# A change to a kernel

A Trainium2 kernel in raw Bass. Each change is traced through the code before it is run; then its result is given, and at the end why.

## The inputs

From the reference program:

~~~python
kernel_name = 'mk_gnn_resnorm_d4_gnn_r8_e485f1'
~~~

The reference program's inputs, by name, type and shape:

~~~text
x: float32 [12500, 128]
src: int32 [212500]
dst: int32 [212500]
edge_attr_128: float32 [212500, 128]
edge_weight: float32 [212500]
L0_gnn_W_self: float32 [128, 128]
L0_gnn_b_self: float32 [128]
L0_gnn_W_neigh: float32 [128, 128]
L0_gnn_b_neigh: float32 [128]
L0_gnn_scale: float32 [256]
L0_gnn_offset: float32 [256]
L1_gnn_W1_0: float32 [128, 32]
L1_gnn_b1_0: float32 [32]
L1_gnn_g1_0: float32 [32]
L1_gnn_be1_0: float32 [32]
L1_gnn_W2_0: float32 [32, 128]
L1_gnn_b2_0: float32 [128]
L1_gnn_g2_0: float32 [128]
L1_gnn_be2_0: float32 [128]
L1_gnn_W1_1: float32 [128, 32]
L1_gnn_b1_1: float32 [32]
L1_gnn_g1_1: float32 [32]
L1_gnn_be1_1: float32 [32]
L1_gnn_W2_1: float32 [32, 128]
L1_gnn_b2_1: float32 [128]
L1_gnn_g2_1: float32 [128]
L1_gnn_be2_1: float32 [128]
L2_gnn_W: float32 [384, 128]
L2_gnn_b: float32 [128]
L2_gnn_gamma: float32 [128]
L2_gnn_beta: float32 [128]
L3_gnn_kernel: float32 [128, 128]
L3_gnn_kernel_attention: float32 [256, 1]
~~~

## The kernel

This version passes the check below. Parts that the changes do not touch are left out, as marked.

~~~python
from contextlib import ExitStack
import numpy as np
import concourse.bass as bass
from concourse import mybir
ALU = mybir.AluOpType
ACT = mybir.ActivationFunctionType
F32 = mybir.dt.float32
BF16 = mybir.dt.bfloat16
F16 = mybir.dt.float16
I32 = mybir.dt.int32
U16 = mybir.dt.uint16
ONLY_DVE = (mybir.EngineType.DVE,)
ONLY_PE = (mybir.EngineType.PE,)
P = 128
BANK = 512
class RankSems:
    def __init__(self, sem, row_in):
        self.hi, self.given, self.plain = sem("rank_hi"), sem("rank_given"), sem("rank_plain")
        self.made, self.rows, self.stored = sem("rank_made"), sem("rank_rows"), sem("rank_stored")
# ... lines 20 to 34 left out
        self.done, self.stored = sem("self_done"), sem("self_stored")
# ... lines 36 to 41 left out
class SumSems:
    def __init__(self, sem, lo, own):
        self.lo = lo
        self.oht, self.smm, self.staged, self.hot = sem("z_oht"), sem("z_smm"), sem("z_staged"), sem("z_hot")
        self.pst, self.oh, self.mm, self.acc = own["pst"], own["oh"], own["mm"], own["acc"]
        self.own, self.ownc = sem("z_own"), [sem("z_ownc0"), sem("z_ownc1")]
class PassSems:
    def __init__(self, nth, first, own, got, got0):
# ... lines 50 to 55 left out
        self.acc = own["acc"]
# ... lines 57 to 88 left out
        self.done, self.half, self.batched = nth * steps, nth * (steps // 2) * 16, nth * batches
        self.add, self.var, self.std, self.rdy, self.ch = own["add"], own["var"], own["std"], own["rdy"], own["ch"]
# ... lines 91 to 98 left out
        self.sums = sem("gin_sums")
# ... lines 100 to 110 left out
def wait(eng, sem, value):
    if not isinstance(value, int) or value > 0:
        eng.wait_ge(sem, value)
class Chain:
    def __init__(self, eng, sem):
        self.eng, self.sem, self.base, self.n = eng, sem, 0, 0
# ... lines 117 to 121 left out
    def sync(self):
        wait(self.eng, self.sem, self.base + self.n)
# ... lines 124 to 126 left out
def gnn_program(nc, t, out):
    x, src, dst = t["x"], t["src"], t["dst"]
    edge_attr, edge_weight = t["edge_attr_128"], t["edge_weight"]
    N, D = x.shape
    E = src.shape[0]
    H = t["L1_gnn_W1_0"].shape[1]
    NB = -(-N // P)
# ... lines 134 to 140 left out
    G = 4
    RING = 8
    BODY = G * RING
    TILES = -(-((E + NB * (P - 1)) // P) // BODY) * BODY
    GROUPS = TILES // G
# ... lines 146 to 149 left out
    HROW = D + 2
    ACCW = 132
# ... lines 152 to 185 left out
    with ctx:
# ... lines 187 to 227 left out
        acc = big[:, 0:NB * ACCW]
        side = big[:, NB * ACCW:2 * NB * ACCW]
        p_all = side[:, 0:NP]
        z_all = side[:, 0:NB * H]
        y_all = acc[:, 0:NP]
        acc_t = acc[:, 0:SPANS * SPAN]
# ... lines 234 to 275 left out
        ps = ctx.enter_context(nc.psum_tensor("ps", [P, 8, BANK], F32))
# ... lines 277 to 299 left out
        earlier = take((CG * P,), BF16)
# ... lines 301 to 305 left out
        take = carver(acc, 0)
# ... lines 307 to 315 left out
        junk_x = acc[:, NP:NP + P // 2 + SG * LOOK // 2].bitcast(BF16)
        x_all = acc[:, 0:NP].rearrange("p (b f) -> p b f", f=D)
# ... lines 318 to 375 left out
        rows = take((RING * G * HROW,))
        pst = take((RING, G, FA))
        onehot = take((4, G, P))
# ... lines 379 to 410 left out
        acc_b = acc[:, 0:NP].rearrange("p (b f) -> p b f", f=D)
        x3 = side[:, 0:NP].rearrange("p (b f) -> p b f", f=D)
        sums4 = acc.rearrange("p (b f) -> p b f", f=ACCW)
# ... lines 414 to 435 left out
        ranks = RankSems(sem, lo_in)
        order = ScatterSems(sem)
        own = SelfSems(sem)
        pairs = PairSems(sem)
        s_pay = [sem(f"s_pay{k}") for k in range(3)]
        got = [sem(f"got{h}") for h in range(RING)]
        attr_in_sems = [sem(f"attr_in{h}") for h in range(4)]
        simple = {k: sem(f"sum_{k}") for k in ("zero", "pst", "oh", "mm", "acc")}
        names = ("pst", "oh", "mm", "acc", "oht")
        KEY_ROWS = [16 * len(range(k, SGROUPS + 1, 4)) for k in range(4)]
        per_pass = ITERS * G * 16
        per_lo = GROUPS // 4 * 16
        per_sum = QUADS // 4 * 16
        p0 = PassSems(0, 0, simple, got, 0)
        sums = SumSems(sem, lo_in, simple)
        p3 = MlpSems({"zero": simple["zero"]} | {k: sem(f"p3_{k}") for k in names + ("tr", "trc", "hmm", "var", "std", "hch", "hid", "msg")},
                     got, [per_pass] * RING, lo_in, [n + 2 * per_sum for n in KEY_ROWS], attr_in_sems)
        p4 = AttentionSems({"zero": simple["zero"]} | {k: sem(f"p4_{k}") for k in names + ("smm", "sc", "exp")},
                           got, [2 * per_pass] * RING, lo_in, [n + 2 * per_sum + per_lo for n in KEY_ROWS])
        n0 = FirstNodeSems(sem)
        BATCH = [(0, 1)] + [(s, s + 2) for s in range(1, NSTEPS - 1, 2)] + [(NSTEPS - 1, NSTEPS)]
        BATCH_OF = [b for b, (first, last) in enumerate(BATCH) for s in range(first, last)]
        SHARE = {2: [2] * NSTEPS, 3: [3] * NSTEPS, 4: [0] * (NSTEPS - 1) + [4]}
        X1_IN = [(NSTEPS - k + 2) // 3 * 16 for k in range(3)]
        nodes = {k: sem(f"node_{k}") for k in ("add", "var", "std", "rdy", "ch", "nrm", "xnew", "st", "tab0", "tab1",
                                               "ptr", "ptrc", "pmm", "pev", "tr")}
        n2, n3, n4 = (NodeSems(nodes, nth, NSTEPS, len(BATCH)) for nth in range(3))
        gin = GinSems(sem)
        edges_a_v = edges_a.rearrange("(t p) f -> p t f", p=P)
        attr_v = edge_attr[0:EC * P, :].rearrange("(p t) f -> p t f", p=P)
        PAY = (0, 64, 448, TILES)
        ATTR_TOTAL = SGROUPS // 2 * 16 * SG
        FILLED = 16 * ((TILES - COLS) // FILL_A)
        TAIL = SGROUPS
        PREP_AT, BIAS_AT, OWN_AT, OWN_GAP, FOLD_AT = 26, 30, 40, 8, 154
        assert OWN_AT + OWN_GAP * (NSTEPS - 1) < FOLD_AT - 2
        LIST_AT, CMP_AT = 50, 74
        ACT_HOT, LATE = 2, 3
        BATCHES = QB // 4
        assert BATCHES * 4 == QB and BATCHES + 6 <= NSTEPS + 2
        def look_bank(q):
            return ps[:, (2, 3, 6, 7)[q % 4], :]
        def unread(q, j):
            w = (j % CG + 1) * P
            if j < CG - 1:
                at = (0, P, 3 * P, 6 * P)[j]
                return asked[:, q % 2, at:at + w]
            region, at = {4: (junk_w, 0), 9: (junk_w, 5 * P), 6: (junk_w, 10 * P), 8: (junk_s, 0), 7: (junk_s, 4 * P), 5: (junk_x, 0)}[j]
            return region[:, at:at + w]
        def columns_in(l, k, u):
            return u * 2 + (GROUPS + l * (QUADS // 4 + 1) + k // 4 + 1)
        def hots_of_act(l, k, u):
            return u * (4 * ACT_HOT) + (l * (QUADS // 4) + k // 4) * (2 * ACT_HOT) + 2 * (k % 4) + 2
        def turn_bank(i):
            return bank_slot((i - 3) % 2)[:, 2 * BANK:3 * BANK]
        def got_rows(b):
            return got_side[:, b, :] if b < SIDE_B else got_work[:, b - SIDE_B, :]
        def blocks_of(table, s):
            return table[bass.ds(s * (BSTEP * P), BSTEP * P), :].rearrange("(b p) f -> p b f", p=P)
        def laps(eng, first, last, step):
            with eng.Fori(first, last) as i:
                for k in range(RING):
                    step(i * RING + k, k, i)
        def run_steps(eng, steps, unroll, lag, step):
            first = max(1, -(-lag // unroll))
            for s in range(first * unroll):
                step(s, s % unroll, s // unroll)
            with eng.Fori(first, steps // unroll) as i:
                for k in range(unroll):
                    step(i * unroll + k, k, i)
            for s in range(steps, steps + lag):
                step(s, s % unroll, s // unroll)
# ... lines 508 to 522 stand in the diff
            return (k - lag) % unroll, u + (k - lag) // unroll
        def load_blocks(eng_type, blk, g, tiles=G):
            _, v = nc.values_load_multi_w_load_instructions(
                blk[0:1, bass.ds(g * tiles, tiles)], eng_type, min_val=0, max_val=NB - 1,
                skip_runtime_bounds_check_because="each tile belongs to one of the NB blocks")
            return v
        def hidden_bank(k):
            return ps[:, (2, 3, 6, 7)[k % 4], :]
        y_bank = ps[:, 4:6, :].rearrange("p a b -> p (a b)")[:, 0:BSTEP * D]
        turned_bank = ps[:, 6:8, :].rearrange("p a b -> p (a b)")[:, 0:BSTEP * D]
        def bank_slot(k):
            return ps[:, 4 * k:4 * k + 4, :].rearrange("p a b -> p (a b)")
        block = ctx.enter_context(nc.Block())
        weight_loads = [
            (raw[:, 0, :], t["L0_gnn_W_self"]), (raw[:, 1, :], t["L0_gnn_W_neigh"]),
            (raw[:, 2, :], t["L3_gnn_kernel"]), (kaug[:, 0:D], t["L3_gnn_kernel"]),
            (ka[:, 0:1], t["L3_gnn_kernel_attention"][0:P, :]), (ka[:, 1:2], t["L3_gnn_kernel_attention"][P:2 * P, :]),
            (raw_bias[:, 0:D], t["L0_gnn_b_self"].partition_broadcast(P)),
            (raw_bias[:, D:2 * D], t["L0_gnn_b_neigh"].partition_broadcast(P)),
            (scale0[:, :], t["L0_gnn_scale"].partition_broadcast(P)),
            (raw_offs, t["L0_gnn_offset"].partition_broadcast(P)),
            (wc[:, :, :], t["L2_gnn_W"].rearrange("(k p) f -> p k f", p=P)),
            (b2c[:, :], t["L2_gnn_b"].partition_broadcast(P)),
            (gamma2[:, :], t["L2_gnn_gamma"].partition_broadcast(P)),
            (beta2[:, :], t["L2_gnn_beta"].partition_broadcast(P)),
        ]
        for l in range(2):
            weight_loads += [(w1[l][:, :], t[f"L1_gnn_W1_{l}"]), (w2[l][:, :], t[f"L1_gnn_W2_{l}"])]
            for c, v in enumerate(("b1", "g1", "be1")):
                weight_loads.append((col_h[l][:, c:c + 1], t[f"L1_gnn_{v}_{l}"].rearrange("(f o) -> f o", o=1)))
            for c, v in enumerate(("b2", "g2", "be2")):
                weight_loads.append((col_d[l][:, c:c + 1], t[f"L1_gnn_{v}_{l}"].rearrange("(f o) -> f o", o=1)))
        PREP = 9
        WIN = 16 * len(weight_loads)
        def x1_in(sp):
            for s in range(NSTEPS):
                wait(sp, n2.add, s - 2)
                sp.dma_start(xin[:, s % 3], blocks_of(x1_tab, s)).then_inc(n0.xl[s % 3], 16)
                if s >= 5:
                    table_out(sp, n2, s - 5)
            for s in range(NSTEPS - 5, NSTEPS):
                table_out(sp, n2, s)
        def table_out(sp, n, s):
            if n is n2:
                tab, row = q_tab, tabrow[:, s % 2, 0:BSTEP * D].rearrange("p (b f) -> p b f", f=D)
            else:
                tab, row = h_tab, tabrow[:, s % 2].rearrange("p (b f) -> p b f", f=HROW)
            sp.wait_ge(n.pev, n.done + s + 1)
            sp.dma_start(blocks_of(tab, s), row).then_inc(n.tab[s % 2], 16)
        def result_out(sp):
            for s in range(NSTEPS):
                sp.wait_ge(n4.nrm, n4.done + s + 1)
                row, at = s * BSTEP * P, s * BSTEP
                if s < NSTEPS - 1:
                    sp.dma_start(blocks_of(out, s), x3[:, at:at + BSTEP, :]).then_inc(n4.st, 16)
                else:
                    sp.wait_ge(n4.xnew, 2 * NSTEPS + 1)
                    full, part = N // P - at, N % P
                    sp.dma_start(out[row:row + full * P, :].rearrange("(b p) f -> p b f", p=P), x3[:, at:at + full, :]).then_inc(n4.st, 16)
                    sp.dma_start(out[row + full * P:N, :], x3[0:part, at + full, :]).then_inc(n4.st, 16)
        @block.sync
        def _(sp):
            sp.wait_ge(s_init, 1)
            for view, arr, there in ((key_i[0], src, s_srcin), (key_i[1], dst, s_dstin), (wt, edge_weight, s_keyin)):
                sp.dma_start(view[:, 0:EC], arr[0:EC * P].rearrange("(p t) -> p t", p=P)).then_inc(there, 16)
                sp.dma_start(view[0:ETAIL, EC:COLS],
                             arr[EC * P:E].rearrange("(p o) -> p o", o=1)).then_inc(there, 16)
            for dst_ap, src_ap in weight_loads:
                sp.dma_start(dst_ap, src_ap).then_inc(s_win, 16)
            sp.wait_ge(s_const, FILL)
            for c in range(COLS, TILES, FILL_A):
                sp.dma_start(edges_a_v[:, c:c + FILL_A, :], fill_a).then_inc(s_fill, 16)
            sp.wait_ge(ranks.stored, 32)
# ... lines 596 to 614 left out
            sp.wait_ge(p0.acc, TILES)
# ... lines 616 to 628 left out
            def edge_in(p, attrs):
                def step(s, k, u):
                    if attrs:
                        wait(sp, p.tr, s - 3)
                        sp.dma_start(attr[:, k % 4], edges_a_v[:, bass.ds(s * G, G), 0:D]).then_inc(p.attr[k % 4], 16)
                    wait(sp, p.oht, s - 3)
                    sp.dma_start(lo_bc[:, k % 4, :], lo_rows[bass.ds(s * (G * P), G * P)].partition_broadcast(P)).then_inc(p.lo[k % 4], 16)
                run_steps(sp, GROUPS, RING, 0, step)
            def pair_in(l):
                def step(s, k, u):
                    wait(sp, sums.oht, s + (l * QUADS - 3))
                    sp.dma_start(pair_bc[:, k % 4, :], pair_lo[bass.ds(s * (4 * P), 4 * P)].partition_broadcast(P)).then_inc(sums.lo[k % 4], 16)
                run_steps(sp, QUADS, RING, 0, step)
# ... lines 642 to 653 left out
            sp.wait_ge(sums.acc, TILES + 2 * PAIR_GROUPS)
# ... lines 655 to 665 left out
        def _(pool):
# ... lines 667 to 742 left out
            gathers(p0, x, D, pay_a_i, p0.mm, 0, rows)
# ... lines 744 to 754 left out
            gathers(p3, q_tab, D, pay_a_i, p3.hmm, 0, rows)
            pool.wait_ge(p3.acc, TILES)
            pool.memset(tabrow, 1.0).then_inc(p4.zero, 1)
            for s in range(NSTEPS):
                pool.wait_ge(n3.nrm, n3.done + s + 1)
                pool.wait_ge(n3.xnew, n3.done + s + 1)
                pool.memset(acc[:, s * BSTEP * D:(s + 1) * BSTEP * D if s < NSTEPS - 1 else NB * ACCW], 0.0).then_inc(p4.zero, 1)
            for k in range(2):
                pool.wait_ge(n3.tab[k], n3.half + NSTEPS // 2 * 16)
            gathers(p4, h_tab, HROW, pay_a_i, p4.mm, 0, rows)
        @block.scalar
        def _(act):
# ... lines 767 to 774 left out
            for n in range(2):
# ... lines 776 to 778 left out
                act.activation(to[:, 0:full, :], of[:, 0:full, :], ACT.Copy).then_inc(o.rows, 1)
                act.activation(to[0:part, full, :], of[0:part, full, :], ACT.Copy).then_inc(o.rows, 1)
            act.wait_ge(o.rows, 4)
# ... lines 782 to 869 left out
            def message_out(l):
                def columns(first, k):
                    act.activation(pair_at[:, k * 4:k * 4 + 16], pair_dst[:, bass.ds(first * 4, 16)], ACT.Copy).then_inc(sums.pst, 1)
                def step(s, k, u):
                    act.wait_ge(sums.smm, s + (l * QUADS + 1))
                    wait(act, sums.mm, s + (GROUPS + l * QUADS - 3))
                    act.activation(pair_msg[:, k % 4, :], ps[:, k % 4, 0:4 * H3], ACT.Copy).then_inc(sums.staged, 1)
                    if k % 4 == 2:
                        wait(act, sums.oh, s + (GROUPS + l * QUADS - 2))
                        columns(s + 2, (k + 2) % RING)
                    if k % 4 < ACT_HOT:
                        hot = pair_hot[:, k % 4, 3, :]
                        done = hots_of_act(l, k, u)
                        if k % 4 == 0:
                            act.wait_ge(sums.pst, columns_in(l, k, u))
                        act.activation(hot, iota_s[:, :], ACT.Abs, scale=-1.0, bias=pair_at[:, k * 4 + 3:k * 4 + 4]).then_inc(sums.hot, 1)
                        act.wait_ge(sums.hot, done - 1)
                        act.activation(hot, hot, ACT.Relu, scale=-1.0, bias=pair_one).then_inc(sums.hot, 1)
# ... lines 888 to 891 left out
                run_steps(act, QUADS, RING, 0, step)
# ... lines 893 to 946 left out
            def gin_act(l):
# ... lines 948 to 964 left out
                if l == 0:
# ... lines 966 to 968 left out
                    run_steps(act, NSTEPS, 2, 0, zout)
# ... lines 970 to 996 left out
            run_steps(act, GROUPS, RING, 4, mlp)
# ... lines 998 to 1003 left out
            run_steps(act, GROUPS, RING, 0, expo)
            last_act()
        @block.tensor
        def _(pe):
# ... lines 1008 to 1017 left out
            for m_ in range(HBATCHES):
                pe.wait_ge(o.hot, m_ + 1)
                if m_ == 0:
                    pe.wait_ge(o.rows, 4)
# ... lines 1022 to 1086 left out
            def sum_step(s, k, u):
                g, (kk, gu) = s - 1, back(k, u, 1, RING)
                if live(g, GROUPS):
                    pe.wait_ge(p0.oh, g + 1)
                    pe.wait_ge(got[kk], gu * (16 * G) + 16 * G)
                    wait(pe, p0.acc, (g - 3) * G)
                    for j in range(G):
                        at = (kk * G + j) * D
                        m = pe.matmul(ps[:, kk % 4, j * D:(j + 1) * D], lhsT=onehot[:, kk % 4, j], rhs=rows[:, at:at + D], start=True, stop=True)
# ... lines 1096 to 1108 left out
            laps(pe, 1, 6, sum_step)
# ... lines 1110 to 1141 left out
            laps(pe, NEXT // RING, GROUPS // RING, sum_step)
            group(GROUPS)
            pe.wait_ge(p0.acc, TILES)
            for i in range(-1, NSTEPS + 2):
                s, g = i + 1, i - 2
                if s < NSTEPS:
                    front = bank_slot(s % 2)
                    wait(pe, n0.relu, s - 1)
                    for j in range(BSTEP):
                        at = (s * BSTEP + j) * D
                        m = pe.transpose(front[:, j * D:(j + 1) * D], acc[:, at:at + D], ident[:, :])
# ... lines 1153 to 1192 left out
            def pair_sums(l):
                def step(s, k, u):
                    g, (kk, gu) = s - LATE, back(k, u, LATE, RING)
                    if live(s, QUADS):
                        bl = load_blocks(ONLY_PE, blk_row, s)
                        pe.wait_ge(sums.oht, s + (l * QUADS + 1))
                    if live(g, QUADS):
                        if not live(s, QUADS):
                            pe.wait_ge(sums.oh, g + (GROUPS + l * QUADS + 1))
                        if kk % 4 < ACT_HOT:
                            pe.wait_ge(sums.hot, hots_of_act(l, kk, gu))
                        else:
                            pe.wait_ge(sums.staged, g + (l * QUADS + 1))
                        if kk % QUADS_G == 0:
                            wait(pe, sums.acc, gu * 2 + (kk // QUADS_G + TILES + l * PAIR_GROUPS - 1))
                    for j in range(4):
                        if live(s, QUADS):
                            m = pe.matmul(ps[:, k % 4, j * H3:(j + 1) * H3], lhsT=pair_turn[:, k % 4, j * P:(j + 1) * P], rhs=z3_flat[:, bass.ds(bl[j] * H3, H3)], start=True, stop=True)
                            if j == 3:
                                m.then_inc(sums.smm, 1)
                        if live(g, QUADS):
                            m = pe.matmul(ps[0:H3, 4 + kk // QUADS_G, :], lhsT=pair_msg[:, kk % 4, j * H3:(j + 1) * H3], rhs=pair_hot[:, kk % 4, j, :],
                                          start=kk % QUADS_G == 0 and j == 0, stop=kk % QUADS_G == QUADS_G - 1 and j == 3)
                            if j == 3:
                                m.then_inc(sums.mm, 1)
                run_steps(pe, QUADS, RING, LATE, step)
# ... lines 1219 to 1258 left out
                        pe.wait_ge(n.ptrc, n.done + g + 1)
                        res = bank_slot(g % 2)
                        for j in range(BSTEP):
                            m = pe.matmul(res[:, j * 2 * D:j * 2 * D + HROW], lhsT=proj_t[:, g % 2, j * D:(j + 1) * D], rhs=kaug[:, :], start=True, stop=True)
                        m.then_inc(n.pmm, 1)
            def gin_pe(l):
                g = gin
                pe.wait_ge(sums.acc, TILES + (l + 1) * PAIR_GROUPS)
                for c in range(PCH):
                    for h in range(4):
                        at = h * PART + c * PW
                        m = pe.matmul(ps[:, c, 0:PW], lhsT=fold3[0:H3, h, :], rhs=acc_t[0:H3, at:at + PW], start=h == 0, stop=h == 3)
                    m.then_inc(g.tr, 1)
                pe.wait_ge(g.sums, l + 1)
                pe.matmul(ps[:, 7, 0:2], lhsT=fold[:, :], rhs=gin_cols[:, 0:2], start=True, stop=True).then_inc(g.fold, 1)
                pe.wait_ge(g.aff, 2 * l + 1)
                pe.matmul(ps[:, 7, 8:9], lhsT=w2r[l][0:H, :], rhs=gin_cols[0:H, 8:9], start=True, stop=True).then_inc(g.fold, 1)
                for i, (c, h) in enumerate(WIDE):
                    if (c, h) == (1, 0):
                        pe.wait_ge(g.hbn, l + 1)
                    if c >= 2:
                        pe.wait_ge(g.ev, l * len(WIDE) + (c - 2) * 4 + h + 1)
                    pe.matmul(ps[:, 4 * (c % 2) + h, 0:PW], lhsT=w2s[h * H:(h + 1) * H, :], rhs=h4[h * H:(h + 1) * H, c * PW:(c + 1) * PW], start=True, stop=True).then_inc(g.mm, 1)
                if l == 0:
                    def narrow(s, k, u):
                        pe.wait_ge(g.act, min(5, -(-(s + 1) * BSTEP * P // (N // 5))))
                        wait(pe, g.zev, s - 1)
                        for j in range(BSTEP):
                            m = pe.matmul(bank_slot(k)[:, j * H:(j + 1) * H], lhsT=y_all[:, bass.ds(s * (BSTEP * P) + j * P, P)], rhs=w1[1][:, :], start=True, stop=True)
                        m.then_inc(g.zmm, 1)
                    write_out(NSTEPS, 2, 0, narrow)
                    pe.wait_ge(g.zev, NSTEPS)
            for l in range(2):
                own_columns(l)
                pair_sums(l)
                gin_pe(l)
            pe.wait_ge(own.bias, 3)
            second_pe()
            pe.wait_ge(n2.pev, n2.done + NSTEPS)
            p = p3
            def mlp(s, k, u):
                if live(s, GROUPS):
                    pe.wait_ge(p.attr[k % 4], u * 32 + (k // 4 * 16 + 16))
                    wait(pe, p.trc, s - 1)
                    for j in range(G):
                        m = pe.transpose(ps[:, k % 2, j * P:(j + 1) * P], attr[:, k % 4, j], ident[:, :])
                    m.then_inc(p.tr, 1)
                g, (kk, gu) = s - 1, back(k, u, 1, RING)
                if live(g, GROUPS):
                    bl = load_blocks(ONLY_PE, blk_a, g)
                    pe.wait_ge(p.trc, g + 1)
                    pe.wait_ge(p.oht, g + 1)
                    pe.wait_ge(p.got[kk], gu * (16 * G) + (p.got0[kk] + 16 * G))
                    wait(pe, p.std, g - 3)
                    wait(pe, p.hid, g - 3)
                    for j in range(G):
                        o = hidden_bank(kk)[:, j * P:(j + 1) * P]
                        at = (kk * G + j) * D
                        pe.matmul(o, lhsT=attr_t[:, kk % 2, j * P:(j + 1) * P], rhs=wc[:, 2, :], start=True, stop=False)
                        pe.matmul(o, lhsT=ident[:, :], rhs=rows[:, at:at + D], start=False, stop=False)
                        m = pe.matmul(o, lhsT=onehot_t[:, kk % 2, j * P:(j + 1) * P], rhs=p_all[:, bass.ds(bl[j] * D, D)], start=False, stop=True)
                    m.then_inc(p.hmm, 1)
                g, kk = s - 5, (k - 5) % RING
                if live(g, GROUPS):
                    pe.wait_ge(p.oh, g + 1)
                    pe.wait_ge(p.msg, g + 1)
                    wait(pe, p.acc, g * G - G)
                    for j in range(G):
                        m = pe.matmul(ps[:, 4 + kk % 2, j * P:(j + 1) * P], lhsT=onehot[:, kk % 4, j], rhs=msg[:, kk % 2, j], start=True, stop=True)
                    m.then_inc(p.mm, 1)
            run_steps(pe, GROUPS, RING, 5, mlp)
            pe.wait_ge(p3.acc, TILES)
            third_pe()
# ... lines 1332 to 1338 stand in the diff
                    pe.wait_ge(q.oht, g + 1)
                    wait(pe, q.sc, g * 4 - 7)
# ... lines 1341 to 1356 stand in the diff
            ch = Chain(dve, s_sort)
            ch.post(dve.tensor_copy(tile_h, tile_no))
            ch.post(dve.memset(small[:, :], 0.0))
            ch.post(dve.memset(cells[:, :], 0.0))
            dve.wait_ge(s_srcin, 32)
            o = ranks
            dve.tensor_scalar(hi_i, key_i[0], 7, None, ALU.arith_shift_right).then_inc(o.hi, 1)
            dve.wait_ge(s_dstin, 32)
            dve.tensor_scalar(span_i, key_i[1], SPAN_BITS, None, ALU.arith_shift_right).then_inc(o.hi, 1)
            dve.wait_ge(o.hi, 2)
            ch.post(dve.tensor_scalar(lo_a, key_i[0], P - 1, None, ALU.bitwise_and))
            dve.wait_ge(o.plain, 3)
            ch(dve.tensor_scalar(span_f, span_i, float(-CENTRE), None, ALU.add))
            dve.scalar_tensor_tensor(out=cell_f, in0=hi_i, scalar=float(SPANS), in1=span_f, op0=ALU.mult, op1=ALU.add).then_inc(o.given, 1)
            dve.wait_ge(s_const, KEY_TAB)
            for m in range(HBATCHES):
                at, w = m * HB, min(HB, COLS - m * HB)
                wait(dve, o.hist, m - 2)
                b, rest = divmod(w, HQ)
                for keys, first, last in ((hi_h, 0, NB), (span_h, NB, KEYS)):
                    n = last - first
                    ins = dve.tensor_tensor(hot[m % 3][:, 0:b, first:last, :], keys[:, at:at + b * HQ].rearrange("p (b c) -> p b c", c=HQ).unsqueeze(2).to_broadcast([P, b, n, HQ]),
                                            key_tab[:, first:last, :].unsqueeze(1).to_broadcast([P, b, n, HQ]), ALU.is_equal)
                    if rest:
                        ins = dve.tensor_tensor(hot[m % 3][:, b, first:last, 0:rest], keys[:, at + b * HQ:at + w].unsqueeze(1).to_broadcast([P, n, rest]),
                                                key_tab[:, first:last, 0:rest], ALU.is_equal)
                ins.then_inc(o.hot, 1)
            dve.wait_ge(o.hist, HBATCHES)
            dve.wait_ge(o.cnt, -(-HBATCHES // 2))
            ch.post(dve.memset(starts_a[0:NB, 0:1], 0.0))
            ch(dve.tensor_tensor_scan(starts_a[0:NB, 1:SPANS * CGROUPS + 1], counts_flat[0:NB, :], counts_flat[0:NB, :], 0.0, ALU.add, ALU.max))
            total = starts_a[0:NB, SPANS * CGROUPS:SPANS * CGROUPS + 1]
            ch(dve.tensor_scalar(small_i[0:NB, 0:1], total, float(P - 1), None, ALU.add))
            ch(dve.tensor_scalar(small_i[0:NB, 1:2], small_i[0:NB, 0:1], 7, None, ALU.arith_shift_right))
            dve.tensor_copy(small[0:NB, 2:3], small_i[0:NB, 1:2]).then_inc(o.given, 1)
            dve.wait_ge(o.made, 3)
            ch.post(dve.tensor_copy(small[:, 3:4], ps[:, 7, 0:1]))
            ch(dve.tensor_scalar(small[:, 4:5], ps[:, 7, 0:1], float(P), None, ALU.mult))
            dve.tensor_scalar(cmp_a[0:NB, :], tile_h[0:NB, :], small[0:NB, 3:4], None, ALU.is_ge).then_inc(o.given, 1)
            ch.post(dve.tensor_scalar(cells[0:NB, 0:SPANS], first_a[0:NB, :, 0], small[0:NB, 4:5], None, ALU.add))
            ch.post(dve.tensor_scalar(cells[0:NB, SPANS:SPANS + 1], total, small[0:NB, 4:5], None, ALU.add))
            ch(dve.tensor_tensor(small[:, 5:6], small[:, 2:3], small[:, 3:4], ALU.add))
            ch(dve.tensor_scalar(small[:, 5:6], small[:, 5:6], -1.0, 0.0, ALU.add, ALU.max))
            for q in range(4):
                ins = dve.tensor_scalar(fill_pos[:, q:q + 1], small[:, 5:6], 4.0, float(q), ALU.mult, ALU.add)
            ins.then_inc(o.ranked, 1)
            dve.wait_ge(o.made, 4)
            ch(dve.tensor_scalar(blk_a[0:1, :].rearrange("p (c t) -> p c t", c=4), ps[0:1, 0:4, 0:TILES // 4], -1.0, None, ALU.add))
            dve.wait_ge(s_const, EARLIER)
            def ask(q):
                dve.wait_ge(o.row_in[q % 4], q // 4 * 16 + 16)
                wait(dve, o.asked, q)
                n = min(SG, COLS - q * SG)
                for g in range(-(-n // CG)):
                    k, first = q % 2 * 2 + g, first_a[0:NB, :, q * (SG // CG) + g]
                    ch.post(dve.tensor_scalar(quarter[0:NB, g, :], first, small[0:NB, 4:5], 0.25, ALU.add, ALU.mult))
                dve.tensor_scalar(asked[:, q % 2, 0:n * P].rearrange("p (j e) -> p j e", e=P), row_bc[:, q % 4, 0:n, P:2 * P], iota_p[:, 0:1], None, ALU.is_equal)
                ch.sync()
                for g in range(-(-n // CG)):
                    ch.post(dve.tensor_copy(split_a[0:NB, q % 2 * 2 + g, 0:SPANS], quarter[0:NB, g, :]))
                ch.sync()
                for g in range(-(-n // CG)):
                    at = split_a[0:NB, q % 2 * 2 + g, :]
                    ins = dve.tensor_tensor(at[:, SPANS:LOOK], quarter[0:NB, g, :], at[:, 0:SPANS], ALU.subtract)
                ins.then_inc(o.asked, 1)
            def place(q):
                n = min(SG, COLS - q * SG)
                dve.wait_ge(o.look, q + 1)
                for j in range(n):
                    c, jj = q * SG + j, j % CG
                    w = (jj + 1) * P
                    dve.scalar_tensor_tensor(out=unread(q, j).rearrange("p (j e) -> p j e", e=P), in0=row_bc[:, q % 4, j - jj:j + 1, 0:P], scalar=cell_f[:, c:c + 1],
# ... lines 1429 to 1540 left out
            dve.memset(acc[:, 0:NP], 0.0).then_inc(p0.zero, 1)
            dve.wait_ge(p0.zero, 1)
            AHEAD = 2
            def stage_edges(p, s, k):
                dve.tensor_copy(pst[:, k], pay_a[:, bass.ds(s * G, G), :]).then_inc(p.pst, 1)
            def weighted_onehot(p, k, j, scale):
                ins = dve.tensor_scalar(onehot[:, k % 4, j], iota[:, :], pst[:, k, j, 0:1], scale, ALU.is_equal, ALU.mult)
                if j == G - 1:
                    ins.then_inc(p.oh, 1)
            def add_tile(p, bl, g, j, pitch, width, tile_sums):
                wait(dve, p.acc, g * G + (p.first * G + j))
                o = acc[:, bass.ds(bl[j] * pitch, width)]
                dve.tensor_tensor(o, o, tile_sums, ALU.add).then_inc(p.acc, 1)
            def sum_step(s, k, u):
# ... lines 1555 to 1560 left out
                if live(g, GROUPS):
                    bl = load_blocks(ONLY_DVE, blk_a, g)
                    dve.wait_ge(p0.mm, g + 1)
                    for j in range(G):
                        add_tile(p0, bl, g, j, D, D, ps[:, kk, j * D:(j + 1) * D])
# ... lines 1566 to 1631 left out
            laps(dve, 1, PAY[1] // (G * RING), sum_step)
            dve.wait_ge(s_pay[1], 16)
            laps(dve, PAY[1] // (G * RING), 6, sum_step)
# ... lines 1635 to 1653 left out
            laps(dve, NEXT // RING, GROUPS // RING, sum_step)
            for s in range(GROUPS, GROUPS + 3):
                group(s)
            dve.wait_ge(p0.acc, TILES)
# ... lines 1658 to 1776 left out
            def pair_sums(l):
                def step(s, k, u):
                    q, (kq, uq) = s - 1, back(k, u, 1, RING)
                    g, (kg, ug) = s - 8, back(k, u, 8, RING)
                    flush = kg % QUADS_G == 0 and live(g, QUADS)
                    if flush:
                        group = ug * 2 + kg // QUADS_G
                        v = load_span(group)
                    if live(s, QUADS):
                        dve.wait_ge(sums.lo[k % 4], u * 32 + (KEY_ROWS[k % 4] + l * per_sum + k // 4 * 16 + 16))
                        wait(dve, sums.smm, s + (l * QUADS - 3))
                        dve.tensor_scalar(pair_turn[:, k % 4, :], pair_bc[:, k % 4, :], iota_p[:, 0:1], None, ALU.is_equal).then_inc(sums.oht, 1)
                    if live(q, QUADS):
                        if kq % 4 == 0:
                            dve.wait_ge(sums.pst, columns_in(l, kq, uq))
                        wait(dve, sums.mm, q + (GROUPS + l * QUADS - 3))
                        for j in range(3 if kq % 4 < ACT_HOT else 4):
                            ins = dve.tensor_scalar(pair_hot[:, kq % 4, j, :], iota_s[:, :], pair_at[:, kq * 4 + j:kq * 4 + j + 1], None, ALU.is_equal)
                        ins.then_inc(sums.oh, 1)
                    if flush:
                        dve.wait_ge(sums.mm, g + (GROUPS + l * QUADS + QUADS_G))
                        wait(dve, sums.acc, group + (TILES + l * PAIR_GROUPS))
                        at = acc_t[0:H3, bass.ds(v * SPAN, SPAN)]
                        dve.tensor_tensor(at, at, ps[0:H3, 4 + kg // QUADS_G, :], ALU.add).then_inc(sums.acc, 1)
                run_steps(dve, QUADS, RING, 8, step)
                dve.wait_ge(sums.acc, TILES + (l + 1) * PAIR_GROUPS)
# ... lines 1803 to 1841 left out
                dve.tensor_tensor(col[9], ps[:, 7, 8:9], col_d[l][:, 0:1], ALU.add).then_inc(g.hbn, 1)
                def wide_of(n):
                    nodes = (n * CH, (n + 1) * CH - 1)
                    return max(i for i, (q, h) in enumerate(WIDE) if h * PART + q * PW <= nodes[1] and h * PART + (q + 1) * PW > nodes[0])
                for n in sorted(range(NCH), key=wide_of):
                    dve.wait_ge(g.ev, l * len(WIDE) + wide_of(n) + 1)
                    ins = dve.bn_stats(bn_part[:, n, :], y_all[:, n * CH:(n + 1) * CH])
                c(ins)
                affine(bn_part.rearrange("p n f -> p (n f)"), 2, bn_cols, col_d[l][:, 1:2], col_d[l][:, 2:3])
                for n in range(5):
                    part = y_all[:, n * (N // 5):(n + 1) * (N // 5)]
                    dve.wait_ge(g.ybn, 5 * l + n + 1)
                    dve.scalar_tensor_tensor(out=part, in0=part, scalar=0.01, in1=part, op0=ALU.mult, op1=ALU.max).then_inc(g.act, 1)
            for l in range(2):
                own_columns(l)
                pair_sums(l)
                gin_dve(l)
            node_dve(n2, 2)
            p = p3
            dve.wait_ge(n2.pev, n2.done + NSTEPS)
            for k in range(2):
                dve.wait_ge(n2.tab[k], n2.half + NSTEPS // 2 * 16)
            def mlp(s, k, u):
                turn, (kt, ut) = s - AHEAD, back(k, u, AHEAD, RING)
                g, kk = s - (AHEAD + 3), (k - (AHEAD + 3)) % RING
                done, kd = s - (AHEAD + 6), (k - (AHEAD + 6)) % 2
                if live(done, GROUPS):
                    bl = load_blocks(ONLY_DVE, blk_a, done)
                def add(j):
                    if live(done, GROUPS):
                        add_tile(p, bl, done, j, D, D, ps[:, 4 + kd, j * P:(j + 1) * P])
                std = spread[:, kk % 4, 1, :]
                def shift(j):
                    v = hid[:, kk % 2, j]
                    return dve.scalar_tensor_tensor(out=v, in0=beta2[:, :], scalar=std[:, j:j + 1], in1=v, op0=ALU.mult, op1=ALU.add)
                if live(s, GROUPS):
                    stage_edges(p, s, k)
                if live(turn, GROUPS):
                    wait(dve, p.hmm, turn - 1)
                    turned_onehot(p, kt, ut, onehot_t[:, kt % 2])
                if live(done, GROUPS):
                    dve.wait_ge(p.mm, done + 1)
                add(0)
                if live(g, GROUPS):
                    dve.wait_ge(p.std, g + 1)
                    wait(dve, p.msg, g - 1)
                    dve.reciprocal(spread[:, kk % 4, 2, :], std).then_inc(p.hch, 1)
                    dve.tensor_tensor(hid[:, kk % 2], hidden_bank(kk).rearrange("p (j f) -> p j f", f=D),
                                      gamma2[:, :].unsqueeze(1).to_broadcast([P, G, D]), ALU.mult).then_inc(p.hch, 1)
                add(1)
                if live(g, GROUPS):
                    for j in range(G):
                        ins = dve.tensor_scalar(onehot[:, kk % 4, j], iota[:, :], pst[:, kk, j, 0:1], None, ALU.is_equal)
                    ins.then_inc(p.oh, 1)
                add(2)
                if live(g, GROUPS):
                    dve.wait_ge(p.hch, g * 2 + 2)
                    shift(0)
                    shift(1)
                add(3)
                if live(g, GROUPS):
                    shift(2)
                    shift(3).then_inc(p.hid, 1)
            run_steps(dve, GROUPS, RING, AHEAD + 6, mlp)
            dve.wait_ge(p.acc, TILES)
            node_dve(n3, 3)
            q = p4
            dve.wait_ge(n3.pev, n3.done + NSTEPS)
            for k in range(2):
                dve.wait_ge(n3.tab[k], n3.half + NSTEPS // 2 * 16)
            ch(dve.tensor_copy(a3[:, :, 0], a_all[:, :]))
            ch(dve.tensor_tensor(a_all[:, :], a_all[:, :], a3[:, :, 0], ALU.subtract))
# ... lines 1914 to 1923 stand in the diff
                    stage_edges(q, turn, kt)
                    wait(dve, q.smm, turn - 3)
                    turned_onehot(q, kt, ut, turned_h[:, kt % 4])
                if live(g, GROUPS):
                    sc = [score[:, kk % 2, f, :] for f in range(4)]
                    parts = ps[:, 6 + kk % 2, 0:3 * G].rearrange("p (j c) -> p j c", c=3)
                    other = rows[:, kk * G * HROW:(kk + 1) * G * HROW].rearrange("p (j f) -> p j f", f=HROW)[:, :, D + 1]
                    dve.wait_ge(q.smm, g + 1)
                    dve.tensor_reduce(sc[0], parts, mybir.AxisListType.X, ALU.add).then_inc(q.sc, 1)
                    dve.wait_ge(q.got[kk], gu * (16 * G) + (q.got0[kk] + 16 * G))
                    dve.wait_ge(q.sc, g * 4 + 1)
                    dve.tensor_tensor(sc[0], sc[0], other, ALU.add).then_inc(q.sc, 1)
                    dve.wait_ge(q.sc, g * 4 + 2)
                    dve.scalar_tensor_tensor(out=sc[1], in0=sc[0], scalar=0.2, in1=sc[0], op0=ALU.mult, op1=ALU.max).then_inc(q.sc, 1)
                    dve.wait_ge(q.sc, g * 4 + 3)
                    wait(dve, q.exp, g - 1)
                    dve.tensor_scalar(sc[2], sc[1], -2.0, 2.0, ALU.max, ALU.min).then_inc(q.sc, 1)
                g, (kk3, _) = s - (AHEAD + 5), back(k, u, AHEAD + 5, RING)
                if live(g, GROUPS):
                    dve.wait_ge(q.exp, g + 1)
                if live(done, GROUPS):
# ... lines 1945 to 1954 stand in the diff
        "L0_gnn_W_self", "L0_gnn_b_self", "L0_gnn_W_neigh", "L0_gnn_b_neigh", "L0_gnn_scale", "L0_gnn_offset",
        "L1_gnn_W1_0", "L1_gnn_b1_0", "L1_gnn_g1_0", "L1_gnn_be1_0", "L1_gnn_W2_0", "L1_gnn_b2_0", "L1_gnn_g2_0", "L1_gnn_be2_0",
        "L1_gnn_W1_1", "L1_gnn_b1_1", "L1_gnn_g1_1", "L1_gnn_be1_1", "L1_gnn_W2_1", "L1_gnn_b2_1", "L1_gnn_g2_1", "L1_gnn_be2_1",
        "L2_gnn_W", "L2_gnn_b", "L2_gnn_gamma", "L2_gnn_beta", "L3_gnn_kernel", "L3_gnn_kernel_attention"]
def kernel(**inputs):
    import numpy as _np
    import concourse.bacc as _bacc
    from concourse import mybir as _mybir
    from concourse.bass_utils import run_bass_kernel_spmd as _run
    nc = _bacc.Bacc("TRN2", target_bir_lowering=False, num_devices=1)
    arrays, args = {}, {}
    for name in _INS:
        a = _np.ascontiguousarray(inputs[name])
        arrays[f"in_{name}_dram"] = a
        args[name] = nc.dram_tensor(f"in_{name}_dram", a.shape, _mybir.dt.from_np(a.dtype), kind="ExternalInput").ap()
    out = nc.dram_tensor("out_0_dram", inputs["x"].shape, _mybir.dt.float32, kind="ExternalOutput").ap()
    gnn_program(nc, args, out)
    r = _run(nc, [arrays], core_ids=[0])
    return r.results[0]["out_0_dram"]
~~~

## The check

Each version is built for the chip and then run in the instruction-level simulator with its race detector on. The run must end, and the outputs must be finite and agree with the reference within bounds. A version can fail by a data race, a semaphore race, a deadlock, NaN or inf, wrong values, a read of memory that it has not written, or a refusal by the build. The simulator fills memory that was never written with NaN and refuses most reads of bytes that still belong to an earlier tile. The race detector takes semaphore waits and drains, with what follows from them, as order. Queue order serves between TensorE's matmuls and transposes, except in the row-tile case below; on another engine it does not order a compute instruction's write after an earlier compute instruction's read, whatever the distance. It also counts as data races, when nothing orders them, two engines on one PSUM bank and 32-partition quadrant, reads included; two matmuls from different row tiles of one tiling mode into one bank and quadrant; and two Pool instructions in which different Q7 cores both read or both write the same 16 partitions, the cores being counted from each operand's start partition. A wait on an engine's compute instruction covers its earlier compute instructions. Most reads of SBUF or PSUM bytes last written under another tensor's name are refused, padding included.

## Change 1, to the kernel above

~~~diff
--- before.py
+++ after.py
@@ -508,15 +508,8 @@
         def write_out(steps, unroll, lag, step):
             for s in range(steps + lag):
                 step(s, s % unroll, s // unroll)
-        def run_thirds(eng, lag, step):
-            laps = GROUPS // (3 * RING)
-            for s in range(3 * RING):
-                step(s, s % RING, s // RING, s % 3)
-            with eng.Fori(1, laps) as i:
-                for k in range(3 * RING):
-                    step(i * (3 * RING) + k, k % RING, i * 3 + k // RING, k % 3)
-            for s in range(laps * 3 * RING, GROUPS + lag):
-                step(s, s % RING, s // RING, s % 3)
+        def weighted_sums(k, j):
+            return ps[:, k % 2 * 2 + j // 2, (j % 2) * 256:(j % 2) * 256 + D + 1]
         def live(s, n):
             return not isinstance(s, int) or 0 <= s < n
         def back(k, u, lag, unroll):
@@ -1332,7 +1325,7 @@
             pe.wait_ge(n3.pev, n3.done + NSTEPS)
             q = p4
             pe.wait_ge(q.zero, NSTEPS + 3)
-            def attend(s, k, u, third):
+            def attend(s, k, u):
                 g, (kk, gu) = s - 1, back(k, u, 1, RING)
                 if live(g, GROUPS):
                     bl = load_blocks(ONLY_PE, blk_a, g)
@@ -1341,16 +1334,16 @@
                     for j in range(G):
                         m = pe.matmul(ps[:, 6 + kk % 2, 3 * j:3 * j + 3], lhsT=turned_h[:, kk % 4, j * P:(j + 1) * P], rhs=a3_flat[:, bass.ds(bl[j] * 3, 3)], start=True, stop=True)
                     m.then_inc(q.smm, 1)
-                g, (kk, gu), sums = s - 4, back(k, u, 4, RING), 2 * ((third - 4) % 3)
+                g, (kk, gu) = s - 4, back(k, u, 4, RING)
                 if live(g, GROUPS):
                     pe.wait_ge(q.oh, g + 1)
                     pe.wait_ge(q.got[kk], gu * (16 * G) + (q.got0[kk] + 16 * G))
-                    wait(pe, q.acc, g * G - 2 * G)
+                    wait(pe, q.acc, g * G - G)
                     for j in range(G):
                         at = (kk * G + j) * HROW
-                        m = pe.matmul(ps[:, sums + j // 2, (j % 2) * 256:(j % 2) * 256 + D + 1], lhsT=onehot[:, kk % 4, j], rhs=rows[:, at:at + D + 1], start=True, stop=True)
+                        m = pe.matmul(weighted_sums(kk, j), lhsT=onehot[:, kk % 4, j], rhs=rows[:, at:at + D + 1], start=True, stop=True)
                     m.then_inc(q.mm, 1)
-            run_thirds(pe, 4, attend)
+            run_steps(pe, GROUPS, RING, 4, attend)
         @block.vector
         def _(dve):
             dve.wait_ge(s_const, TILE_NO)
@@ -1914,10 +1907,10 @@
             ch(dve.tensor_copy(a3[:, :, 1], a_all[:, :]))
             dve.tensor_tensor(a3[:, :, 2], a_all[:, :], a3[:, :, 1], ALU.subtract).then_inc(q.zero, 1)
             dve.wait_ge(q.zero, NSTEPS + 3)
-            def attend(s, k, u, third):
+            def attend(s, k, u):
                 turn, (kt, ut) = s - AHEAD, back(k, u, AHEAD, RING)
                 g, (kk, gu) = s - (AHEAD + 4), back(k, u, AHEAD + 4, RING)
-                done, sums = s - (AHEAD + 8), 2 * ((third - (AHEAD + 8)) % 3)
+                done, kd = s - (AHEAD + 8), (k - (AHEAD + 8)) % RING
                 if live(done, GROUPS):
                     bl = load_blocks(ONLY_DVE, blk_a, done)
                 if live(turn, GROUPS):
@@ -1945,10 +1938,10 @@
                     dve.wait_ge(q.mm, done + 1)
                 for j in range(G):
                     if live(done, GROUPS):
-                        add_tile(q, bl, done, j, ACCW, D + 1, ps[:, sums + j // 2, (j % 2) * 256:(j % 2) * 256 + D + 1])
+                        add_tile(q, bl, done, j, ACCW, D + 1, weighted_sums(kd, j))
                     if live(g, GROUPS):
                         weighted_onehot(q, kk3, j, score[:, kk3 % 2, 3, j:j + 1])
-            run_thirds(dve, AHEAD + 8, attend)
+            run_steps(dve, GROUPS, RING, AHEAD + 8, attend)
             dve.wait_ge(q.acc, TILES)
             node_dve(n4, 4)
 _INS = ["x", "src", "dst", "edge_attr_128", "edge_weight",
~~~

### Trace

1. The diff, hunk by hunk.
- Hunk 1 deletes `run_thirds` and adds `weighted_sums(k, j)`, a PSUM view in bank `k % 2 * 2 + j // 2`, columns from 0 or 256, width `D + 1`.
- Hunk 2 drops `third` from the PE `attend`.
- Hunk 3 changes the PE wait on `q.acc` from `g*G - 2*G` to `g*G - G`, the target from banks 0-5 to `weighted_sums(kk, j)`, and the driver to `run_steps(pe, GROUPS, RING, 4, attend)`.
- Hunk 4 drops `third` from the DVE `attend` and defines `kd = (k - (AHEAD + 8)) % RING`.
- Hunk 5 makes the adds read `weighted_sums(kd, j)` and drives DVE with `run_steps(dve, GROUPS, RING, AHEAD + 8, attend)`.

2. Operand shape. j = 0, 1 go to the first bank at columns 0 and 256; j = 2, 3 go to the second bank at the same columns. Width is 129 with D = 128 (`ka` splits the kernel at P and P columns are transposed), so the second slice ends at 385 of 512. Each matmul stays in one fp32 bank. `start=True, stop=True` on each: the Trainium skill's PSUM page says `first_mm` clears bits over the bank and not data, and nothing accumulates here, so tile j = 0 survives j = 1. The DVE add has one PSUM input and one SBUF input, which is legal.

3. Do writer and reader name the same bank for the same group? PE group g at step s = g + 4 has kk = (k - 4) % 8. For g = 0, s = 4, kk = 0: banks 0, 1. g = 1: banks 2, 3. g = 2: banks 0, 1. DVE handles done = g at s = g + 10. For g = 0, s = 10, k = 2, kd = (2 - 10) % 8 = 0: banks 0, 1. For g = 7, s = 17, k = 1, kd = (1 - 10) % 8 = 7: banks 2, 3; PE for g = 7 at s = 11, k = 3, has kk = 7. RING is even, so a lap change preserves parity. The last group, GROUPS - 1, is odd since GROUPS is a multiple of 8 (`TILES` is a multiple of 32): kd = 7 on DVE, kk = 7 on PE.

4. Do the drivers cover every step once? PE: lag 4, `first = max(1, 1)` = 1, steps 0-7, then Fori from 1 to GROUPS // 8, then GROUPS to GROUPS + 3. DVE: lag 10, `first` = 2, steps 0-15, Fori from 2, then GROUPS to GROUPS + 9. `live` returns true on a symbolic step; the smallest symbolic done is 16 - 10 = 6, and the smallest PE mm group is 8 - 4 = 4, both valid. In the tail `live(turn)` goes false at GROUPS + 2 and `live(done)` is still true at GROUPS + 9. Nothing is skipped or repeated. The lap `u` handed over is s // 8, as `run_thirds` handed `i * 3 + k // RING`.

5. Is the overwrite guarded? Group g reuses banks last read for g - 2. `add_tile` increments `p.acc` once per tile, so groups 0 to g - 2 complete give (g - 1) * 4. The PE wait is g * 4 - 4, the same number. g = 0 gives -4 and g = 1 gives 0: `wait` emits none, and both bank pairs are fresh in this pass. g = 2 waits for 4, which is all four adds of group 0. g = 8 waits for 28, groups 0-6. For the last, GROUPS - 1, it is TILES - 8. The old offset of 2 * G would have been one group short with two pairs; the hunk moves it. Whether `p4.first` is 0 lies in left-out lines; the final `q.acc` wait for `TILES` and the DVE wait built on `first` fit 0.

6. Can PE and DVE meet in one bank and quadrant? While DVE reads group g - 1, PE may write group g in the other pair. PE cannot start g + 1, which shares the pair of g - 1, before acc reaches g * 4. Scores use banks 6 and 7 (`6 + kk % 2`), disjoint from 0-3. In the other direction, DVE reads after `dve.wait_ge(q.mm, done + 1)`, and that increment sits on the group's last matmul. The TensorE page states that matmuls complete in program order, so one increment covers four.

7. Does the tighter wait close a cycle? Take mm(h), PE step h + 4. It needs the adds of h - 2, made at DVE step h + 8. What can hold DVE until then?
- At DVE step h + 8, turn = h + 6 waits `q.smm` >= h + 3, which is smm(h + 2), PE step h + 3: earlier than mm(h).
- The score group is h + 2, waiting `q.smm` >= h + 3: the same instruction.
- `q.exp` >= h + 2 needs the exponent of h + 1, whose scores DVE made a step before; the `expo` body is left out and unchanged.
- `q.mm` >= h - 1 means mm(h - 2), PE step h + 2.
- `got` for h + 2 needs its ring slot free, released by mm(h - 6).
None of these is at or behind mm(h).

8. The PE side on the way there: smm(h + 3) precedes mm(h) in step h + 4. It waits `q.oht` >= h + 4 (DVE step h + 5) and `q.sc` >= (h + 3) * 4 - 7 = 4h + 5, the first score op of group h + 1, at DVE step h + 7. DVE step h + 7 waits for mm(h - 3) and smm(h + 1), both behind PE. And mm(h) needs oh(h), also from DVE step h + 7, where `g = s - 7`. So step h + 8 is one step later than the old latest requirement, and it still advances. No cycle.

9. Start and end. h = 2: PE step 6 waits acc 4 from DVE step 10. DVE steps 0-10 need at most smm(4), PE step 5, and mm(0), PE step 4; both are issued. End: mm(GROUPS - 1) needs the adds of GROUPS - 3, at DVE step GROUPS + 7, in the tail; it needs mm(GROUPS - 3) only.

10. Other buffers that leaned on pace. `onehot` has 4 slots: oh(h) is written at DVE step h + 7 after `q.mm` >= h - 2, so mm(h - 4) has read its slot. `pst` has 8 slots: it is read for h at step h + 7 and rewritten at h + 10; the acc waits inside step h + 9's adds (for h = 0, where step 9 has no adds, the `q.sc` waits of step 9) lie on DVE instructions issued after those reads, and cover them. Row slots are freed by `p4.mm`, after mm(h), which itself follows the DVE score read through oh(h). The new PE wait only adds order.

11. Names. `sums` inside each `attend` is gone, and no printed line left there uses it. `weighted_sums` closes over `ps` and `D`, both defined before. Both printed users of `run_thirds` are converted; a left-out user cannot be seen. Banks 4 and 5 now stay idle in this pass, with nothing waiting on them.

12. Weighing. The riskiest new access is PE's matmul of group g into the pair holding g - 2's sums; `wait(pe, q.acc, g * G - G)` closes it exactly, and parity agrees on both engines. The liveness walk leaves slack of at least one PE step. Each tile's values and add order stay as before. The forecast is a pass.

Verdict before the run: it passes the check (chance of passing: 96 in 100).

### Result

The version passed the check. It also gave the right result on a Trainium2 chip.

## Why change 1 passed

A near version failed with a data race:

~~~text
PsumBankConflict: PSUM bank conflict (core 0): DVE READ(ps) and the earlier PE WRITE(ps) both use PSUM bank 1, partitions 0-31, and nothing orders them: the earlier instruction is PE instruction #34570 and engine DVE is only synchronized with PE instructions through #34568.
Prior Instruction I-37922 :  PE Matmult out=[dt.float32@ps_set+770:[[4096, 128], [1, 129]]] in=[dt.float32@work_set+650:[[14720, 128], [1, 129]], dt.float32@work_set+4896:[[14720, 128], [1, 128]]] start_tensor_calc=True stop_tensor_calc=True tile_size=(128, 128) tile_position=(0, 0) 
[cut]
~~~

From that version to this one:

~~~diff
--- before.py
+++ after.py
@@ -510,6 +510,5 @@
                 step(s, s % unroll, s // unroll)
         def weighted_sums(k, j):
-            t = k % 4 * G + j
-            return ps[:, t // 3, t % 3 * (D + 1):(t % 3 + 1) * (D + 1)]
+            return ps[:, k % 2 * 2 + j // 2, (j % 2) * 256:(j % 2) * 256 + D + 1]
         def live(s, n):
             return not isinstance(s, int) or 0 <= s < n
@@ -1340,5 +1339,5 @@
                     pe.wait_ge(q.oh, g + 1)
                     pe.wait_ge(q.got[kk], gu * (16 * G) + (q.got0[kk] + 16 * G))
-                    wait(pe, q.acc, g * G - 3 * G)
+                    wait(pe, q.acc, g * G - G)
                     for j in range(G):
                         at = (kk * G + j) * HROW
~~~

Two bank pairs now serve all groups, so the easiest break is PE writing group g into the pair that DVE still reads for g - 2. `wait(pe, q.acc, g * G - G)` holds PE until (g - 1) * 4 adds are done, exactly groups 0 to g - 2. Neighbouring groups use disjoint pairs, because `k % 2 * 2 + j // 2` gives banks 0, 1 or 2, 3, and `kk` on PE and `kd` on DVE have the same parity for one group.

The near version packed three tiles to a bank over a ring of four groups. With t = `k % 4 * G + j`, group 0 ends with t = 3 in bank 1, and group 1 starts with t = 4 and 5 in bank 1. Its wait `g * G - 3 * G` covered only groups up to g - 4, so nothing held group 1's write back from DVE's read of group 0. The message fits: offset 770 is bank 1, column 258, which is t % 3 = 2, so t = 5. The DVE read is likely t = 3 of the group before; the message does not name it.

The deciding rule is the PSUM page's: TensorE and VectorE may not access one bank and quadrant at once, even in disjoint columns. The checker's message applies the same rule.

The trace in hindsight. The forecast was right. Steps 3, 5 and 6 decided it: matching parity, a wait of g * 4 - 4 that covers groups 0 to g - 2, and disjoint pairs for neighbouring groups. Recounted: the last wait is TILES - 8, the second slice ends at 385, and `q.sc` needs 4h + 5. Step 5 inferred that `p4.first` is 0, step 7 took the `expo` body as unchanged, and steps 7 and 10 took the release of row slots from left-out lines. The pass settles these doubts, and the one about a cycle from the tighter wait, for the simulator; the separate chip run also gave the right result.

To carry over. When PSUM tiles are repacked, list the banks of each group and of its neighbours. Unless the reader waits for the new write too, that write must be ordered after another engine's reads of every group whose tiles share any bank and quadrant with it, not only of the group in the same columns.
